# A change to a kernel

A Trainium2 kernel in raw Bass. Each change is traced through the code before it is run; then its result is given, and at the end why.

## The inputs

From the reference program:

~~~python
kernel_name = 'mk_gnn_resnorm_d2_gnn_r32_c5f608'
~~~

The reference program's inputs, by name, type and shape:

~~~text
x: float32 [10000, 512]
src: int32 [5000]
dst: int32 [5000]
edge_attr_512: float32 [5000, 512]
L0_gnn_W: float32 [512, 512]
L0_gnn_b: float32 [512]
L1_gnn_Wq: float32 [512, 512]
L1_gnn_bq: float32 [512]
L1_gnn_Wr: float32 [512, 1536]
L1_gnn_br: float32 [512]
L1_gnn_Wk: float32 [512, 512]
L1_gnn_bk: float32 [512]
L1_gnn_Wv: float32 [512, 512]
L1_gnn_bv: float32 [512]
L1_gnn_Wo: float32 [512, 512]
L1_gnn_bo: float32 [512]
L1_gnn_gamma: float32 [512]
L1_gnn_beta: float32 [512]
~~~

## The kernel

This version passes the check below. Parts that the changes do not touch are left out, as marked.

~~~python
from contextlib import ExitStack
import concourse.bass as bass
from concourse import mybir
F32 = mybir.dt.float32
F32R = mybir.dt.float32r
BF16 = mybir.dt.bfloat16
I32 = mybir.dt.int32
ALU = mybir.AluOpType
ACT = mybir.ActivationFunctionType
AX = mybir.AxisListType
P = 128
N = 10000
E = 5000
D = 512
H = 8
K = D // P
NT = -(-N // P)
NP = NT * P
ET = -(-E // P)
EP = ET * P
BE = 2 * P
NB = EP // BE
# ... lines 23 to 27 left out
WR_EDGE, W0, WR_SRC, WR_DST, WQ, WK, WV, WO = range(8)
# ... lines 29 to 31 left out
HOMES = 12
def wait(eng, sem, count):
    if isinstance(count, int) and count <= 0:
        return
    eng.wait_ge(sem, count)
def wait_alone(eng, sem, count, passed):
    eng.wait_ge(sem, count)
    eng.sem_inc(passed, 1)
def landed(j, s, k, ring):
# ... lines 41 to 47 stand in the diff
    bounds = [head, end] if split is None else [head, split, end]
    for first, last in zip(bounds, bounds[1:]):
# ... lines 50 to 56 stand in the diff
    to = g.x1_homes[i % HOMES][:, 0:n * D].rearrange("p (t d) -> p t d", t=n)
    nc.sync.dma_start(to, g.x1_table[4 * i * P:(4 * i + n) * P, :].rearrange("(t p) d -> p t d", p=P)).then_inc((g.node_in + g.x1_out)[i % HOMES], 16)
class Shared:
    pass
def gnn_kernel(nc, x, dst_in, src_in, eid_in, ea, weights, br, bv, rows, out):
    g = Shared()
    g.x, g.dst_in, g.src_in, g.eid_in, g.ea, g.weights = x, dst_in, src_in, eid_in, ea, weights
    g.br, g.bv, g.rows, g.out = br, bv, rows, out
# ... lines 65 to 71 left out
    g.edge_part = dram("edge_part", [NB, P, K * BE], F32)
    g.sum_table = dram("sum_table", [EP + P, D], F32)
    g.x1_table = dram("x1_table", [NP, D], F32)
    g.coef_table = dram("coef_table", [NB, H, 2 * BE], F32)
    g.msg_table = dram("msg_table", [EP + P, D], F32)
    with ExitStack() as whole:
        def sem(name, ctx=whole):
            return ctx.enter_context(nc.semaphore(name))
# ... lines 80 to 86 left out
        g.node_in = [sem(f"node_rows_in{s}") for s in range(8)]
# ... lines 88 to 90 left out
            g.w_hi = sb(weights_only, "w_hi", [P, NW, K * D], F32R)
            g.w_lo = sb(weights_only, "w_lo", [P, NW, K * D], F32R)
# ... lines 93 to 96 left out
        g.ident = sb(whole, "ident", [P, P])
        g.ones = sb(whole, "ones", [P, P])
# ... lines 99 to 102 left out
        g.edge_idx = sb(whole, "edge_idx", [P, ET, 4], I32)
        g.is_last = sb(whole, "is_last", [P, ET])
        g.br_col = sb(whole, "br_col", [P, K])
        g.bv_col = sb(whole, "bv_col", [P, K])
# ... lines 107 to 111 left out
        def w(half, slot, k, lo=0, n=D):
            return half[:, slot, k * D + lo:k * D + lo + n]
        def product(pe, to, left, right, first, last):
            pe.matmul(to, left[0], right[1], start=first, stop=False)
            pe.matmul(to, left[1], right[0], start=False, stop=False)
            return pe.matmul(to, left[0], right[0], start=False, stop=last)
# ... lines 118 to 124 left out
        g.acc_x = sb(whole, "acc_x", [P, D])
        g.acc_xx = sb(whole, "acc_xx", [P, D])
        g.sum_y = sb(whole, "sum_y", [P, D])
        g.sum_xx = sb(whole, "sum_xx", [P, D])
# ... lines 129 to 132 left out
    sb, sem = g.sb, g.sem
# ... lines 134 to 336 left out
def aggregate_stage(nc, g):
    sb, sem = g.sb, g.sem
    R = 4
    with ExitStack() as ctx:
        ea_rows = sb(ctx, "ea_rows", [P, R, D])
        x_rows = sb(ctx, "x_rows", [P, R, D])
        scaled = sb(ctx, "scaled_rows", [P, 2, D])
        dinv_src = sb(ctx, "dinv_src", [P, R, 1])
# ... lines 345 to 348 left out
        carry = sb(ctx, "count_carry", [ET, 1])
        deg = sb(ctx, "dst_degree", [P, 4, ET])
        ea_hi = sb(ctx, "ea_hi", [P, 2, K, BE], F32R)
        ea_lo = sb(ctx, "ea_lo", [P, 2, K, BE], F32R)
        run = sb(ctx, "run", [P, R, K, P])
        sums = sb(ctx, "sums", [P, 2, D])
        part = sb(ctx, "part", [P, K, BE])
        w_stage = sb(ctx, "w_stage_later", [P, 2, WH])
# ... lines 357 to 363 stand in the diff
        g.row_out = row_out
        r_mm, part_ok, part_out = sem("edge_part_in_psum"), sem("edge_part_ready"), sem("edge_part_out")
        deg_step = sem("dst_degree_step")
        RUNS, ENDS, CARRIED, CARRY_TURNED, COUNTED, TURNED, DEGREES, ROOTS, DINV_DST = 2, 4, 5, 6, 7, 8, 9, 10, 11
        w_in = [sem(f"weights_in{s}") for s in range(2)]
        w_hi_ok, w_lo_ok = sem("later_weights_high"), sem("later_weights_low")
        def by_k(row):
            return row.rearrange("p (k e) -> p k e", k=K)
        with nc.Block() as block:
            @block.gpsimd
            def _(pool):
                def rows_of(table, to, t, i):
                    at = bass.IndirectOffsetOnAxis(ap=g.edge_idx[:, t, i:i + 1], axis=0)
                    return nc.gpsimd.indirect_dma_start(out=to, out_offset=None, in_=table, in_offset=at)
# ... lines 378 to 385 left out
            def _(act):
                act.wait_ge(deg_step, DEGREES)
                nc.scalar.activation(deg[:, 1, :], deg[:, 0, :], ACT.Sqrt).then_inc(deg_step, 1)
                def step(j, s, on):
# ... lines 390 to 520 left out
def node_stage(nc, g):
    sb, sem = g.sb, g.sem
    with ExitStack() as ctx:
        RX = 8
        RS = 4
# ... lines 526 to 542 left out
        ps_t, ps_o = ps[0:2], ps[4:8]
        b_in, b_ok = g.const_in, sem("node_b_ok")
        x_in, rn_in = g.node_in, g.sum_in
        agg_ok = sem("node_agg_ok")
        turned, hi_ok, lo_ok, mm_ok = (sem(n) for n in ("node_turned", "node_high", "node_low", "node_product"))
# ... lines 548 to 554 left out
        with nc.Block() as block:
# ... lines 556 to 652 left out
            def _(pe):
                pe.wait_ge(b_ok, 4)
                def step(j, s, on):
# ... lines 656 to 665 left out
                    if on(3):
# ... lines 667 to 669 left out
                        for k in range(K):
                            tr = pe.transpose(ps_t[h][:, k * P:(k + 1) * P], gr[:, h, k * P:(k + 1) * P], g.ident[:])
                        tr.then_inc(turned, 1)
                sweep(pe, NT, 5, 8, 8, step)
def edge_stage(nc, g):
    sb, sem = g.sb, g.sem
    SN = 4
    with ExitStack() as ctx:
        idx = sb(ctx, "edge_gather_idx", [P, 2, 2], I32)
        idx2 = sb(ctx, "edge_gather_idx2", [P, 2, 1], I32)
        rows = sb(ctx, "edge_rows", [P, 2, 2, D])
        again = sb(ctx, "dst_rows_again", [P, 2, D])
        part = sb(ctx, "part_in", [P, 2, K, BE])
        vt = sb(ctx, "v_turned", [P, 2, K, BE])
        coef = sb(ctx, "coef_all", [P, K, 2, BE])
        carry = sb(ctx, "carry", [P, K])
        q_rows = sb(ctx, "q_rows", [P, 2, D])
        k_rows = sb(ctx, "k_rows", [P, 2, D])
        score = sb(ctx, "score", [P, 2, H])
# ... lines 689 to 692 left out
        expo = sb(ctx, "expo", [H, 2, BE])
        both = sb(ctx, "dst_rows_and_msg", [P, 2, D])
        node = sb(ctx, "node_rows", [P, SN, D])
        bq_row = sb(ctx, "bq_row", [P, D])
        bk_row = sb(ctx, "bk_row", [P, D])
        ps = g.banks(ctx, "pse")
        ps_r, ps_qk, ps_t, ps_o = ps[0:2], ps[2:4], ps[4:6], ps[6:8]
        def scores(b):
            bank = ps_t[1] if isinstance(b, int) and b == NB - 1 else ps_o[1]
            return bank[0:H, 0:BE]
        xt = [h[:, W0, :].rearrange("p (o k e) -> p o k e", o=2, k=K) for h in (g.w_hi, g.w_lo)]
        rt = [h[:, WR_EDGE, 0:K * BE].rearrange("p (k e) -> p k e", k=K) for h in (g.w_hi, g.w_lo)]
        st = [h[:, WR_EDGE, K * BE:].rearrange("p (k e) -> p k e", k=K) for h in (g.w_hi, g.w_lo)]
        def two(banks):
            return [b[:].rearrange("p (m e) -> p m e", m=2) for b in banks]
        const_in, init_ok = g.const_in, sem("edge_init")
        idx_ok, again_idx = sem("edge_idx_ok"), sem("again_idx_ok")
        rows_in = [sem(f"rows_in{s}") for s in range(2)]
        again_in = [sem(f"again_in{s}") for s in range(2)]
        part_in = [sem(f"part_and_starts_in{s}") for s in range(2)]
        turned, x_hi, x_lo = sem("x_turned"), sem("x_high"), sem("x_low")
        r_mm, r_sum, r_hi, r_lo = sem("r_product"), sem("r_summed"), sem("r_high"), sem("r_low")
        q_mm, q_ok, k_mm, k_ok = sem("q_product"), sem("q_rows_ok"), sem("k_product"), sem("k_rows_ok")
        v_mm, v_ok = sem("v_product"), sem("v_ok")
        qk_ok, score_ok, a_t = sem("qk_multiplied"), sem("score_ok"), sem("score_turned")
        gap_ok, exp_ok, cp_ok = sem("gaps_ok"), sem("exp_ok"), sem("coef_ok")
        cp_out, coef_in = sem("coef_stored"), sem("coef_in")
        mul_ok, scan_ok, s_hi, s_lo = sem("v_weighted"), sem("v_summed"), sem("sum_high"), sem("sum_low")
        o_mm, u_ok, m_added, uu_ok, uu_added, xx_ok, xx_added = (sem(n) for n in (
            "o_product", "dst_rows_and_msg_ok", "msg_added", "sums_squared", "sum_squares_added", "dst_rows_squared", "dst_squares_added"))
        u_out = [sem(f"dst_rows_and_msg_out{s}") for s in range(2)]
        g.u_out = u_out
        node_in = sem("node_in")
# ... lines 726 to 731 stand in the diff
            return LAST if isinstance(i, int) and i == NT - 1 else P
        with nc.Block() as block:
            @block.sync
            def _(sp):
                sp.dma_start(bq_row[:], g.rows[1:2, :].to_broadcast([P, D])).then_inc(const_in, 16)
                sp.dma_start(bk_row[:], g.rows[2:3, :].to_broadcast([P, D])).then_inc(const_in, 16)
                def step(j, s, on):
                    if on(4):
                        for q in range(2):
                            sp.wait_ge(u_ok, 2 * (j - 4) + q + 1)
                            sp.dma_start(g.msg_table[bass.ds((j - 4) * BE + q * P, P), :], both[:, q, :]).then_inc(u_out[q], 16)
                    if on(0):
                        if isinstance(j, int) and j == 0:
                            for q in range(2):
                                sp.wait_ge(rows_in[q], 32)
# ... lines 747 to 749 left out
                        sp.dma_start(goes_b[:, s, :], g.goes_row[0:1, bass.ds(j * BE, BE)].to_broadcast([H, BE])).then_inc(part_in[s], 16)
                    if on(2):
                        wait(sp, scan_ok, K * (j - 2))
                        sp.wait_ge(cp_ok, j - 1)
                        c = g.coef_table[bass.ds(j - 2, 1), :, :].rearrange("b h n -> (b h) n")
                        sp.dma_start(c, expo[:].rearrange("h c e -> h (c e)")).then_inc(cp_out, 16)
                        sp.wait_ge(cp_out, 16 * (j - 2) + 16)
                        for half in range(2):
                            of = c.rearrange("(k two) n -> two k n", two=2)[half:half + 1, :, :]
                            sp.dma_start(coef[half * 64:(half + 1) * 64, :, :, :].rearrange("p k c e -> p k (c e)"),
                                         of.to_broadcast([64, K, 2 * BE])).then_inc(coef_in, 16)
                    if on(1):
                        wait(sp, sq_added, SN * (j - 1))
                        for q in range(SN):
                            i = (j - 1) * SN + q
# ... lines 765 to 779 stand in the diff
            @block.gpsimd
            def _(pool):
                nc.gpsimd.memset(carry[:], 0.0).then_inc(init_ok, 1)
                nc.gpsimd.memset(top[:, :, 0:1], 0.0).then_inc(init_ok, 1)
                nc.gpsimd.memset(total[:, :, 0:1], 0.0).then_inc(init_ok, 1)
                def gather(j, q):
                    t = 2 * j + q
                    if not (isinstance(j, int) and j == 0):
                        pool.wait_ge(turned, 4 * (j - 1) + 3 + q)
                    nc.gpsimd.tensor_copy(idx[:, q, 0:1], g.edge_idx[:, bass.ds(t, 1), 1]).then_inc(idx_ok, 1)
                    nc.gpsimd.tensor_copy(idx[:, q, 1:2], g.edge_idx[:, bass.ds(t, 1), 3]).then_inc(idx_ok, 1)
                    wait_alone(pool, idx_ok, 2 * t + 2, g.passed)
# ... lines 792 to 811 stand in the diff
                    if on(4):
                        for q in range(2):
                            t = 2 * (j - 4) + q
                            pool.wait_ge(xx_ok, t + 1)
                            wait(pool, xx_added, t)
                            nc.gpsimd.tensor_tensor(g.sum_xx[:], g.sum_xx[:], again[:, q, :], ALU.add).then_inc(xx_added, 1)
                    if on(3):
                        for q in range(2):
                            t = 2 * (j - 3) + q
                            wait(pool, xx_added, t - 1)
                            nc.gpsimd.tensor_copy(idx2[:, q, :], g.edge_idx[:, bass.ds(t, 1), 3]).then_inc(again_idx, 1)
# ... lines 823 to 829 stand in the diff
                    if not (isinstance(j, int) and j == 0):
                        act.wait_ge(r_mm, j) if o == 0 else act.wait_ge(q_mm, 2 * j)
                    for q in range(2):
                        act.wait_ge(turned, 4 * j + 2 * o + q + 1)
                        nc.scalar.copy(xt[0][:, o, :, q * P:(q + 1) * P], ps_t[q][:].rearrange("p (k e) -> p k e", k=K)).then_inc(x_hi, 1)
                def step(j, s, on):
                    if on(4):
                        for q in range(2):
                            t = 2 * (j - 4) + q
                            act.wait_ge(m_added, t + 1)
                            nc.scalar.activation(ps_o[q][:], both[:, q, :], ACT.Square).then_inc(uu_ok, 1)
                            nc.scalar.activation(again[:, q, :], again[:, q, :], ACT.Square).then_inc(xx_ok, 1)
                    if on(3):
                        act.wait_ge(scan_ok, K * (j - 3) + K)
                        wait(act, o_mm, 2 * (j - 3))
                        nc.scalar.copy(st[0], vt[:, (s - 3) % 2, :, :]).then_inc(s_hi, 1)
                    if on(0):
                        high(j, 0)
                    if on(1):
                        act.wait_ge(r_sum, 2 * j)
                        nc.scalar.copy(rt[0], part[:, (s - 1) % 2, :, :]).then_inc(r_hi, 1)
                    if on(2):
                        act.wait_ge(gap_ok, j - 1)
# ... lines 853 to 860 stand in the diff
                    if on(0):
                        high(j, 1)
                    if on(1):
                        act.wait_ge(v_mm, j)
# ... lines 865 to 871 stand in the diff
                dve.wait_ge(const_in, 80)
                dve.wait_ge(init_ok, 3)
                def low(j, o):
                    for q in range(2):
                        dve.wait_ge(x_hi, 4 * j + 2 * o + q + 1)
                        v.tensor_tensor(xt[1][:, o, :, q * P:(q + 1) * P], ps_t[q][:].rearrange("p (k e) -> p k e", k=K),
                                        xt[0][:, o, :, q * P:(q + 1) * P].bitcast(F32), ALU.subtract).then_inc(x_lo, 1)
                def maxima(b, s):
                    dve.wait_ge(a_t, b + 1)
                    dve.wait_ge(part_in[s], 2 * landed(b, s, 0, 2))
                    m, st0 = top[:, s, :], start_b[:]
                    v.tensor_scalar(st0, goes_b[:, s, :], 1.0, -START, ALU.subtract, ALU.mult).then_inc(mine, 1)
                    dve.wait_ge(mine, MINE * b + 1)
                    v.tensor_tensor_scan(m[:, 1:], st0, scores(b), m[:, 0:1], ALU.add, ALU.max).then_inc(mine, 1)
                    dve.wait_ge(mine, MINE * b + 2)
                    wait(dve, cp_out, 16 * b)
                    v.tensor_copy(top[:, 1 - s, 0:1], m[:, BE:BE + 1])
                    v.tensor_tensor(expo[:, 0, :], m[:, 0:BE], st0, ALU.add).then_inc(mine, 1)
                    dve.wait_ge(mine, MINE * b + 3)
                    v.tensor_tensor(expo[:, 0, :], expo[:, 0, :], m[:, 1:], ALU.subtract)
                    v.tensor_tensor(expo[:, 1, :], scores(b), m[:, 1:], ALU.subtract).then_inc(gap_ok, 1)
                def coefficients(b, s):
                    z = total[:, s, :]
                    dve.wait_ge(exp_ok, b + 1)
                    v.tensor_tensor_scan(z[:, 1:], expo[:, 0, :], expo[:, 1, :], z[:, 0:1], ALU.mult, ALU.add).then_inc(mine, 1)
                    dve.wait_ge(mine, MINE * b + 4)
                    v.tensor_copy(total[:, 1 - s, 0:1], z[:, BE:BE + 1])
                    v.tensor_tensor(expo[:, 0, :], expo[:, 0, :], z[:, 0:BE], ALU.mult)
# ... lines 900 to 930 stand in the diff
                            last = g.is_last[:, bass.ds(t, 1)]
                            dve.wait_ge(o_mm, t + 1)
                            dve.wait_ge(again_in[q], 16 * (j - 4) + 16)
                            wait(dve, u_out[q], 16 * (j - 4))
                            wait(dve, uu_ok, t - 1)
                            v.scalar_tensor_tensor(both[:, q, :], ps_o[q][:], last, again[:, q, :], ALU.mult, ALU.add).then_inc(u_ok, 1)
                            wait(dve, m_added, t)
# ... lines 938 to 947 stand in the diff
                            t = 2 * (j - 4) + q
                            wait(dve, uu_added, t)
                            dve.wait_ge(uu_ok, t + 1)
# ... lines 951 to 991 stand in the diff
                    for q in range(2):
                        i = 4 * j + 2 * o + q
                        pe.wait_ge(rows_in[q], 32 * j + 32)
                        wait(pe, x_lo, i - 1)
                        for k in range(K):
                            tr = pe.transpose(ps_t[q][:, k * P:(k + 1) * P], rows[:, q, o, k * P:(k + 1) * P], g.ident[:])
                        tr.then_inc(turned, 1)
                def by_columns(slots, parts, ms):
                    n = len(slots) * K
                    for m in ms:
                        for i in range(n):
                            slot, k = slots[i // K], i % K
                            mm = g.product(pe, two(ps_r)[m // 2][:, m % 2, :], [g.w(h, slot, k, m * P, P) for h in (g.w_hi, g.w_lo)],
                                           parts(i // K, k), i == 0, i == n - 1)
                    return mm
                def by_rows(to, left, slot):
# ... lines 1008 to 1060 stand in the diff
    RY = 8
    RM = 8
    AHEAD = 6
    PAIR, NORM = 8, 11
    with ExitStack() as ctx:
        more = sb(ctx, "fin_x1_more", [P, HOMES - 8, K * D])
        consts = sb(ctx, "fin_consts", [P, 3, K])
# ... lines 1068 to 1080 left out
        bias = sb(ctx, "fin_bias", [P, RM, 1])
        ps = g.banks(ctx, "psf")
        g.x1_homes = g.x1_homes + [more[:, i, :] for i in range(HOMES - 8)]
        scale = ps[1]
# ... lines 1085 to 1100 left out
        u_ok, sums_ok, tot_ok, var_ok, std_ok, spread_ok, wide_ok, coef_ok = (sem(n) for n in (
            "fin_x_copied", "fin_sums", "fin_totals", "fin_var_ok", "fin_std", "fin_spread_ok", "fin_wide", "fin_coef"))
        u_in = g.sum_in + g.ea_in
        x_in = g.node_in + g.x1_out
# ... lines 1105 to 1165 left out
                def copy(j):
                    i = j // 4
                    act.wait_ge(x_in[i % HOMES], x_before[i % HOMES] + 16 * (i // HOMES + 1))
                    wait(act, sum_ok, j - R + 1)
                    nc.scalar.copy(u(j), x1(j)).then_inc(u_ok, 1)
# ... lines 1171 to 1248 left out
    def padded(rows, n, fill=0):
        to = np.full((n,) + rows.shape[1:], fill, rows.dtype)
# ... lines 1251 to 1272 left out
~~~

## The check

Each version is built for the chip and then run in the instruction-level simulator with its race detector on. The run must end, and the outputs must be finite and agree with the reference within bounds. A version can fail by a data race, a semaphore race, a deadlock, NaN or inf, wrong values, a read of memory that it has not written, or a refusal by the build. The simulator fills memory that was never written with NaN and refuses most reads of bytes that still belong to an earlier tile. The race detector takes semaphore waits and drains, with what follows from them, as order. Queue order serves between TensorE's matmuls and transposes, except in the row-tile case below; on another engine it does not order a compute instruction's write after an earlier compute instruction's read, whatever the distance. It also counts as data races, when nothing orders them, two engines on one PSUM bank and 32-partition quadrant, reads included; two matmuls from different row tiles of one tiling mode into one bank and quadrant; and two Pool instructions in which different Q7 cores both read or both write the same 16 partitions, the cores being counted from each operand's start partition. A wait on an engine's compute instruction covers its earlier compute instructions. Most reads of SBUF or PSUM bytes last written under another tensor's name are refused, padding included.

## Change 1, to the kernel above

~~~diff
--- before.py
+++ after.py
@@ -41,7 +41,7 @@
     if isinstance(j, int):
         return 16 * ((j - k) // ring + 1)
     return (j - s) * (16 // ring) + 16 * ((s - k) // ring + 1)
-def sweep(eng, n, lag, unroll, head, step, split=None):
+def sweep(eng, n, lag, unroll, head, step, split=None, tail=True):
     end = head + (n - head) // unroll * unroll
     for j in range(head):
         step(j, j % unroll, lambda k, of=n, j=j: 0 <= j - k < of)
@@ -50,7 +50,7 @@
         with eng.Fori(0, (last - first) // unroll) as i:
             for s in range(unroll):
                 step(i * unroll + (first + s), s, lambda k, of=n, first=first: first < of)
-    for j in range(end, n + lag):
+    for j in range(end, n + lag) if tail else ():
         step(j, j % unroll, lambda k, of=n, j=j: 0 <= j - k < of)
 def load_x1(nc, g, i):
     n = min(4, NT - 4 * i)
@@ -357,7 +357,7 @@
         ps = g.banks(ctx, "psa")
         ps_ea, ps_x, ps_back, ps_r = ps[0:2], ps[2:4], ps[4:6], ps[6:8]
         ea_in = g.ea_in
-        x_in = [sem(f"x_rows_and_dinv_in{s}") for s in range(R)]
+        x_in = g.x_in = [sem(f"x_rows_and_dinv_in{s}") for s in range(R)]
         scaled_ok, ea_t, x_t = sem("rows_scaled"), sem("ea_transposed"), sem("x_transposed")
         ea_hi_ok, ea_lo_ok, scan_ok, back_ok = (sem(n) for n in ("ea_high", "ea_low", "rows_summed", "sums_turned"))
         row_ok, row_out = sem("sum_rows_ready"), [sem(f"sum_rows_out{s}") for s in range(2)]
@@ -726,6 +726,14 @@
         sq_ok, sq_added, x_added = sem("square_ok"), sem("square_added"), sem("node_added")
         mine = sem("edge_vector_step")
         MINE = 5
+        coef_wide = sem("coef_wide")
+        Z = NB - 1
+        pick = part[0:H, 0, 0:2, :].rearrange("h k (two p) -> h (k two) p", two=2)
+        wide = ps_t + ps_r
+        late = [again, rows[:, :, 0, :], rows[:, :, 1, :]]
+        late_in = [(again_in, 16 * NB - 32), (rows_in, 32 * NB + 16), (g.x_in, 32 * ET // 4 + 16)]
+        late_u = [both, both, k_rows]
+        late_o = [ps_o, ps_qk, ps_o]
         def nodes_up_to(b):
             return min(SN * (b + 1), NT) if isinstance(b, int) else SN * (b + 1)
         def n_nodes(i):
@@ -765,15 +773,31 @@
                             if isinstance(i, int) and i >= NT:
                                 continue
                             sp.dma_start(node[:, q, :], g.x1_table[bass.ds(i * P, P), :]).then_inc(node_in, 16)
-                    if isinstance(j, int) and j == NB:
-                        sp.wait_ge(r_mm, NB)
-                        for i in range(4):
-                            load_x1(nc, g, i)
-                    if isinstance(j, int) and j == NB + 1:
-                        sp.wait_ge(q_mm, 2 * NB)
-                        for i in range(4, 6):
-                            load_x1(nc, g, i)
-                sweep(sp, NB, 4, 2, 6, step)
+                sweep(sp, NB, 4, 2, 6, step, tail=False)
+                def store_u(b):
+                    for q in range(2):
+                        sp.wait_ge(u_ok, 2 * b + q + 1)
+                        sp.dma_start(g.msg_table[b * BE + q * P:b * BE + (q + 1) * P, :], late_u[max(b - Z + 2, 0)][:, q, :]).then_inc(u_out[q], 16)
+                store_u(Z - 3)
+                sp.wait_ge(r_mm, NB)
+                for i in range(4):
+                    load_x1(nc, g, i)
+                sp.wait_ge(scan_ok, K * (Z - 1))
+                sp.wait_ge(cp_ok, Z)
+                c = g.coef_table[Z - 1, :, :]
+                sp.dma_start(c, expo[:].rearrange("h c e -> h (c e)")).then_inc(cp_out, 16)
+                sp.wait_ge(cp_out, 16 * Z)
+                for half in range(2):
+                    of = c.rearrange("(k two) n -> two k n", two=2)[half:half + 1, :, :]
+                    sp.dma_start(coef[half * 64:(half + 1) * 64, :, :, :].rearrange("p k c e -> p k (c e)"), of.to_broadcast([64, K, 2 * BE])).then_inc(coef_in, 16)
+                sp.wait_ge(q_mm, 2 * NB)
+                for i in range(4, 6):
+                    load_x1(nc, g, i)
+                sp.wait_ge(sq_added, SN * Z)
+                for q in range(NT - SN * Z):
+                    sp.dma_start(node[:, q, :], g.x1_table[(SN * Z + q) * P:(SN * Z + q + 1) * P, :]).then_inc(node_in, 16)
+                for b in range(Z - 2, NB):
+                    store_u(b)
                 sp.wait_ge(const_in, 80)
                 for q in range(2):
                     sp.wait_ge(u_out[q], 16 * NB)
@@ -792,20 +816,19 @@
                     for o in range(2):
                         nc.gpsimd.indirect_dma_start(out=rows[:, q, o, :], out_offset=None, in_=g.x1_table,
                                                      in_offset=bass.IndirectOffsetOnAxis(ap=idx[:, q, o:o + 1], axis=0)).then_inc(rows_in[q], 16)
+                def weigh(b):
+                    for q in range(2):
+                        pool.wait_ge(k_ok, 2 * b + q + 1)
+                        nc.gpsimd.tensor_tensor(k_rows[:, q, :], k_rows[:, q, :], q_rows[:, q, :], ALU.mult).then_inc(qk_ok, 1)
                 def step(j, s, on):
                     if on(0):
                         gather(j, 0)
                         gather(j, 1)
                     if on(2):
-                        if not (isinstance(j, int) and j == NB + 1):
-                            for q in range(2):
-                                pool.wait_ge(k_ok, 2 * (j - 2) + q + 1)
-                                nc.gpsimd.tensor_tensor(k_rows[:, q, :], k_rows[:, q, :], q_rows[:, q, :], ALU.mult).then_inc(qk_ok, 1)
+                        weigh(j - 2)
                         pool.wait_ge(node_in, 16 * nodes_up_to(j - 2))
                         for q in range(SN):
                             i = (j - 2) * SN + q
-                            if isinstance(i, int) and i >= NT:
-                                continue
                             wait(pool, x_added, i)
                             r = slice(0, n_nodes(i))
                             nc.gpsimd.tensor_tensor(g.acc_x[r, :], g.acc_x[r, :], node[r, q, :], ALU.add).then_inc(x_added, 1)
@@ -823,7 +846,51 @@
                             wait_alone(pool, again_idx, t + 1, g.passed)
                             nc.gpsimd.indirect_dma_start(out=again[:, q, :], out_offset=None, in_=g.x1_table,
                                                          in_offset=bass.IndirectOffsetOnAxis(ap=idx2[:, q, :], axis=0)).then_inc(again_in[q], 16)
-                sweep(pool, NB, 4, 2, 6, step)
+                sweep(pool, NB, 4, 2, 6, step, tail=False)
+                def add_nodes(b):
+                    pool.wait_ge(node_in, 16 * nodes_up_to(b))
+                    for i in range(SN * b, nodes_up_to(b)):
+                        pool.wait_ge(x_added, i)
+                        n = slice(0, n_nodes(i))
+                        nc.gpsimd.tensor_tensor(g.acc_x[n, :], g.acc_x[n, :], node[n, i - SN * b, :], ALU.add).then_inc(x_added, 1)
+                def take_node_squares(b, dst_squares):
+                    for i in range(SN * b, nodes_up_to(b)):
+                        pool.wait_ge(sq_ok, i + 1)
+                        pool.wait_ge(sq_added, i)
+                        pool.wait_ge(xx_added, dst_squares)
+                        n = slice(0, n_nodes(i))
+                        nc.gpsimd.tensor_tensor(g.sum_xx[n, :], g.sum_xx[n, :], node[n, i - SN * b, :], ALU.subtract).then_inc(sq_added, 1)
+                def add_dst_squares(b, rows_of, nodes):
+                    for q in range(2):
+                        t = 2 * b + q
+                        pool.wait_ge(xx_ok, t + 1)
+                        pool.wait_ge(xx_added, t)
+                        pool.wait_ge(sq_added, nodes)
+                        nc.gpsimd.tensor_tensor(g.sum_xx[:], g.sum_xx[:], rows_of[:, q, :], ALU.add).then_inc(xx_added, 1)
+                weigh(Z - 1)
+                add_nodes(Z - 1)
+                add_dst_squares(Z - 3, again, SN * (Z - 1))
+                for i in range(3):
+                    for q in range(2):
+                        t = 2 * (Z - 2 + i) + q
+                        if i == 0:
+                            pool.wait_ge(xx_added, t - 1)
+                        elif i == 1:
+                            pool.wait_ge(turned, 4 * NB)
+                        nc.gpsimd.indirect_dma_start(out=late[i][:, q, :], out_offset=None, in_=g.x1_table,
+                                                     in_offset=bass.IndirectOffsetOnAxis(ap=g.edge_idx[:, t, 3:4], axis=0)).then_inc(late_in[i][0][q], 16)
+                pool.wait_ge(r_lo, NB - 1)
+                nc.gpsimd.affine_select(out=pick, in_=g.ones[0:H, :].unsqueeze(1).to_broadcast([H, K, P]), compare_op=ALU.is_ge, fill=0.0, base=0,
+                                        pattern=[[P, K], [1, P]], channel_multiplier=-(D // H)).then_inc(init_ok, 1)
+                pool.wait_ge(init_ok, 4)
+                nc.gpsimd.affine_select(out=pick, in_=pick, compare_op=ALU.is_ge, fill=0.0, base=D // H - 1,
+                                        pattern=[[-P, K], [-1, P]], channel_multiplier=D // H).then_inc(init_ok, 1)
+                weigh(Z)
+                take_node_squares(Z - 1, 2 * (Z - 2))
+                add_nodes(Z)
+                take_node_squares(Z, 2 * (Z - 2))
+                for i in range(3):
+                    add_dst_squares(Z - 2 + i, late[i], NT)
             @block.scalar
             def _(act):
                 def high(j, o):
@@ -853,8 +920,6 @@
                         nc.scalar.activation(expo[:], expo[:], ACT.Exp, scale=float(D // H) ** -0.5).then_inc(exp_ok, 1)
                         for q in range(SN):
                             i = (j - 2) * SN + q
-                            if isinstance(i, int) and i >= NT:
-                                continue
                             act.wait_ge(x_added, i + 1)
                             r = slice(0, n_nodes(i))
                             nc.scalar.activation(node[r, q, :], node[r, q, :], ACT.Square).then_inc(sq_ok, 1)
@@ -865,7 +930,43 @@
                         wait(act, s_lo, j - 2)
                         for m in range(K):
                             nc.scalar.activation(vt[:, (s - 1) % 2, m, :], two(ps_r)[m // 2][:, m % 2, :], ACT.Identity, bias=g.bv_col[:, m:m + 1]).then_inc(v_ok, 1)
-                sweep(act, NB, 4, 2, 6, step)
+                sweep(act, NB, 4, 2, 6, step, tail=False)
+                def squares(b, u, rows_of, to):
+                    for q in range(2):
+                        act.wait_ge(m_added, 2 * b + q + 1)
+                        nc.scalar.activation(to[q][:], u[:, q, :], ACT.Square).then_inc(uu_ok, 1)
+                        nc.scalar.activation(rows_of[:, q, :], rows_of[:, q, :], ACT.Square).then_inc(xx_ok, 1)
+                def exponents(b):
+                    act.wait_ge(gap_ok, b + 1)
+                    nc.scalar.activation(expo[:], expo[:], ACT.Exp, scale=float(D // H) ** -0.5).then_inc(exp_ok, 1)
+                def node_squares(b):
+                    for i in range(SN * b, nodes_up_to(b)):
+                        act.wait_ge(x_added, i + 1)
+                        n = slice(0, n_nodes(i))
+                        nc.scalar.activation(node[n, i - SN * b, :], node[n, i - SN * b, :], ACT.Square).then_inc(sq_ok, 1)
+                def sum_high(b):
+                    act.wait_ge(scan_ok, K * b + K)
+                    act.wait_ge(o_mm, 2 * b)
+                    nc.scalar.copy(st[0], vt[:, b % 2, :, :]).then_inc(s_hi, 1)
+                squares(Z - 3, both, again, ps_o)
+                exponents(Z - 1)
+                node_squares(Z - 1)
+                act.wait_ge(r_sum, 2 * NB)
+                nc.scalar.copy(rt[0], part[:, Z % 2, :, :]).then_inc(r_hi, 1)
+                sum_high(Z - 2)
+                exponents(Z)
+                act.wait_ge(v_mm, NB)
+                act.wait_ge(s_lo, Z - 1)
+                for m in range(K):
+                    nc.scalar.activation(vt[:, Z % 2, m, :], two(ps_r)[m // 2][:, m % 2, :], ACT.Identity, bias=g.bv_col[:, m:m + 1]).then_inc(v_ok, 1)
+                sum_high(Z - 1)
+                squares(Z - 2, late_u[0], late[0], late_o[0])
+                node_squares(Z)
+                for m in range(K):
+                    act.wait_ge(scan_ok, K * Z + m + 1)
+                    nc.scalar.copy(rt[0][:, m, :], vt[:, Z % 2, m, :]).then_inc(s_hi, 1)
+                squares(Z - 1, late_u[1], late[1], late_o[1])
+                squares(Z, late_u[2], late[2], late_o[2])
             @block.vector
             def _(dve):
                 v = nc.vector
@@ -900,31 +1001,48 @@
                     v.reciprocal(start_b[:], z[:, 1:]).then_inc(mine, 1)
                     dve.wait_ge(mine, MINE * b + 5)
                     v.tensor_tensor(expo[:], expo[:], start_b[:].unsqueeze(1).to_broadcast([H, 2, BE]), ALU.mult).then_inc(cp_ok, 1)
-                def sums_of_v(b, s):
+                def weigh_v(b, s):
                     dve.wait_ge(coef_in, 32 * b + 32)
                     dve.wait_ge(v_ok, K * b + K)
                     v.tensor_tensor(vt[:, s, :, :], vt[:, s, :, :], coef[:, :, 1, :], ALU.mult).then_inc(mul_ok, 1)
                     dve.wait_ge(mul_ok, 2 * b + 1)
-                    for m in range(K):
-                        v.tensor_tensor_scan(vt[:, s, m, :], coef[:, m, 0, :], vt[:, s, m, :], carry[:, m:m + 1], ALU.mult, ALU.add).then_inc(scan_ok, 1)
+                def scan_v(s, m):
+                    v.tensor_tensor_scan(vt[:, s, m, :], coef[:, m, 0, :], vt[:, s, m, :], carry[:, m:m + 1], ALU.mult, ALU.add).then_inc(scan_ok, 1)
+                def keep_carry(b, s):
                     dve.wait_ge(scan_ok, K * b + K)
                     v.tensor_copy(carry[:], vt[:, s, :, BE - 1]).then_inc(mul_ok, 1)
-                def add_q(b):
-                    for q in range(2):
-                        dve.wait_ge(q_mm, 2 * b + q + 1)
-                        wait(dve, qk_ok, 2 * (b - 1) + q + 1)
-                        v.tensor_tensor(q_rows[:, q, :], ps_qk[q][:], bq_row[:], ALU.add).then_inc(q_ok, 1)
+                def sums_of_v(b, s):
+                    weigh_v(b, s)
+                    for m in range(K):
+                        scan_v(s, m)
+                    keep_carry(b, s)
+                def sum_low(b, s):
+                    dve.wait_ge(s_hi, b + 1)
+                    v.tensor_tensor(st[1], vt[:, s, :, :], st[0].bitcast(F32), ALU.subtract).then_inc(s_lo, 1)
+                def add_q(b, q):
+                    dve.wait_ge(q_mm, 2 * b + q + 1)
+                    wait(dve, qk_ok, 2 * (b - 1) + q + 1)
+                    v.tensor_tensor(q_rows[:, q, :], ps_qk[q][:], bq_row[:], ALU.add).then_inc(q_ok, 1)
+                def add_k(b, q):
+                    dve.wait_ge(k_mm, 2 * b + q + 1)
+                    v.tensor_tensor(k_rows[:, q, :], ps_qk[q][:], bk_row[:], ALU.add).then_inc(k_ok, 1)
+                def sum_scores(b, q):
+                    dve.wait_ge(qk_ok, 2 * b + q + 1)
+                    wait(dve, a_t, b)
+                    v.tensor_reduce(score[:, q, :], k_rows[:, q, :].rearrange("p (h d) -> p h d", h=H), AX.X, ALU.add).then_inc(score_ok, 1)
+                def add_part(b, s):
+                    r = part[:, s, :, :]
+                    dve.wait_ge(r_mm, b + 1)
+                    dve.wait_ge(part_in[s], 2 * landed(b, s, 0, 2))
+                    for h in range(2):
+                        v.tensor_tensor(r[:, 2 * h:2 * h + 2, :], two(ps_r)[h], r[:, 2 * h:2 * h + 2, :], ALU.add).then_inc(r_sum, 1)
+                def r_low(b, s):
+                    dve.wait_ge(r_hi, b + 1)
+                    v.tensor_tensor(rt[1], part[:, s, :, :], rt[0].bitcast(F32), ALU.subtract).then_inc(r_lo, 1)
                 def step(j, s, on):
-                    final = isinstance(j, int) and j == NB
                     if on(2):
                         for q in range(2):
-                            t = 2 * (j - 2) + q
-                            dve.wait_ge(k_mm, t + 1)
-                            v.tensor_tensor(k_rows[:, q, :], ps_qk[q][:], bk_row[:], ALU.add).then_inc(k_ok, 1)
-                        if isinstance(j, int) and j == NB + 1:
-                            for q in range(2):
-                                dve.wait_ge(k_ok, 2 * (j - 2) + q + 1)
-                                v.tensor_tensor(k_rows[:, q, :], k_rows[:, q, :], q_rows[:, q, :], ALU.mult).then_inc(qk_ok, 1)
+                            add_k(j - 2, q)
                     if on(4):
                         for q in range(2):
                             t = 2 * (j - 4) + q
@@ -938,10 +1056,7 @@
                             v.scalar_tensor_tensor(g.sum_y[:], ps_o[q][:], last, g.sum_y[:], ALU.mult, ALU.add).then_inc(m_added, 1)
                     if on(2):
                         for q in range(2):
-                            t = 2 * (j - 2) + q
-                            dve.wait_ge(qk_ok, t + 1)
-                            wait(dve, a_t, j - 2)
-                            v.tensor_reduce(score[:, q, :], k_rows[:, q, :].rearrange("p (h d) -> p h d", h=H), AX.X, ALU.add).then_inc(score_ok, 1)
+                            sum_scores(j - 2, q)
                     if on(4):
                         dve.wait_ge(sq_added, nodes_up_to(j - 3))
                         for q in range(2):
@@ -951,41 +1066,112 @@
                             v.tensor_tensor(g.acc_xx[:], g.acc_xx[:], ps_o[q][:], ALU.add).then_inc(uu_added, 1)
                     if on(3):
                         sums_of_v(j - 3, (s - 3) % 2)
-                        dve.wait_ge(s_hi, j - 2)
-                        v.tensor_tensor(st[1], vt[:, (s - 3) % 2, :, :], st[0].bitcast(F32), ALU.subtract).then_inc(s_lo, 1)
-                    r = part[:, (s - 1) % 2, :, :]
+                        sum_low(j - 3, (s - 3) % 2)
                     if on(1):
-                        dve.wait_ge(r_mm, j)
-                        dve.wait_ge(part_in[(s - 1) % 2], 2 * landed(j, s, 1, 2))
-                        for h in range(2):
-                            v.tensor_tensor(r[:, 2 * h:2 * h + 2, :], two(ps_r)[h], r[:, 2 * h:2 * h + 2, :], ALU.add).then_inc(r_sum, 1)
+                        add_part(j - 1, (s - 1) % 2)
                     if on(2):
                         maxima(j - 2, s)
                     if on(0):
                         low(j, 0)
                     if on(1):
-                        dve.wait_ge(r_hi, j)
-                        v.tensor_tensor(rt[1], r, rt[0].bitcast(F32), ALU.subtract).then_inc(r_lo, 1)
-                    if final:
-                        add_q(j - 1)
+                        r_low(j - 1, (s - 1) % 2)
                     if on(2):
                         coefficients(j - 2, s)
-                    if on(1) and not final:
-                        add_q(j - 1)
+                    if on(1):
+                        for q in range(2):
+                            add_q(j - 1, q)
                     if on(0):
                         low(j, 1)
                     if on(2):
                         for q in range(SN):
                             i = (j - 2) * SN + q
-                            if isinstance(i, int) and i >= NT:
-                                continue
                             dve.wait_ge(sq_ok, i + 1)
                             wait(dve, sq_added, i)
                             if q == 0:
                                 wait(dve, uu_added, 2 * (j - 4) + 2)
                             rows_of = slice(0, n_nodes(i))
                             v.tensor_tensor(g.acc_xx[rows_of, :], g.acc_xx[rows_of, :], node[rows_of, q, :], ALU.add).then_inc(sq_added, 1)
-                sweep(dve, NB, 4, 2, 6, step)
+                sweep(dve, NB, 4, 2, 6, step, tail=False)
+                def add_rows(b, q, o, rows_of, rows_sem, rows_count, to):
+                    t = 2 * b + q
+                    dve.wait_ge(o_mm, t + 1)
+                    dve.wait_ge(rows_sem[q], rows_count)
+                    if to is k_rows:
+                        dve.wait_ge(score_ok, 2 * NB)
+                    else:
+                        dve.wait_ge(u_out[q], 16 * b)
+                        dve.wait_ge(uu_ok, t - 1)
+                    v.scalar_tensor_tensor(to[:, q, :], o[q][:], g.is_last[:, t:t + 1], rows_of[:, q, :], ALU.mult, ALU.add).then_inc(u_ok, 1)
+                def add_messages(b, q, o):
+                    t = 2 * b + q
+                    dve.wait_ge(m_added, t)
+                    v.scalar_tensor_tensor(g.sum_y[:], o[q][:], g.is_last[:, t:t + 1], g.sum_y[:], ALU.mult, ALU.add).then_inc(m_added, 1)
+                def add_sum_squares(b, q, o):
+                    t = 2 * b + q
+                    dve.wait_ge(uu_added, t)
+                    dve.wait_ge(uu_ok, t + 1)
+                    v.tensor_tensor(g.acc_xx[:], g.acc_xx[:], o[q][:], ALU.add).then_inc(uu_added, 1)
+                def late_rows(i, q):
+                    add_rows(Z - 2 + i, q, late_o[i], late[i], late_in[i][0], late_in[i][1], late_u[i])
+                    add_messages(Z - 2 + i, q, late_o[i])
+                for q in range(2):
+                    add_k(Z - 1, q)
+                for q in range(2):
+                    add_rows(Z - 3, q, ps_o, again, again_in, 16 * (Z - 2), both)
+                    add_messages(Z - 3, q, ps_o)
+                for q in range(2):
+                    sum_scores(Z - 1, q)
+                dve.wait_ge(sq_added, SN * (Z - 1))
+                for q in range(2):
+                    add_sum_squares(Z - 3, q, ps_o)
+                maxima(Z - 1, (Z - 1) % 2)
+                weigh_v(Z - 2, Z % 2)
+                scan_v(Z % 2, 0)
+                add_part(Z, Z % 2)
+                scan_v(Z % 2, 1)
+                r_low(Z, Z % 2)
+                add_q(Z, 0)
+                scan_v(Z % 2, 2)
+                add_q(Z, 1)
+                scan_v(Z % 2, 3)
+                keep_carry(Z - 2, Z % 2)
+                coefficients(Z - 1, (Z - 1) % 2)
+                for q in range(2):
+                    add_k(Z, q)
+                sum_low(Z - 2, Z % 2)
+                for q in range(2):
+                    sum_scores(Z, q)
+                maxima(Z, Z % 2)
+                weigh_v(Z - 1, (Z - 1) % 2)
+                coefficients(Z, Z % 2)
+                for m in range(K):
+                    scan_v((Z - 1) % 2, m)
+                keep_carry(Z - 1, (Z - 1) % 2)
+                late_rows(0, 0)
+                sum_low(Z - 1, (Z - 1) % 2)
+                late_rows(0, 1)
+                for q in range(2):
+                    add_sum_squares(Z - 2, q, late_o[0])
+                def last_low(m):
+                    dve.wait_ge(s_hi, Z + m + 1)
+                    v.tensor_tensor(rt[1][:, m, :], vt[:, Z % 2, m, :], rt[0][:, m, :].bitcast(F32), ALU.subtract).then_inc(s_lo, 1)
+                dve.wait_ge(v_ok, K * NB)
+                dve.wait_ge(mul_ok, 2 * Z)
+                for m in range(K):
+                    to = vt[:, Z % 2, m, :]
+                    dve.wait_ge(coef_wide, m + 1)
+                    v.tensor_tensor(to, to, wide[m][:, BE:], ALU.mult).then_inc(mul_ok, 1)
+                    dve.wait_ge(mul_ok, 2 * Z + m + 1)
+                    v.tensor_tensor_scan(to, wide[m][:, 0:BE], to, carry[:, m:m + 1], ALU.mult, ALU.add).then_inc(scan_ok, 1)
+                    if m >= 1:
+                        last_low(m - 1)
+                last_low(K - 1)
+                for i in (1, 2):
+                    for q in range(2):
+                        late_rows(i, q)
+                for i in (1, 2):
+                    for q in range(2):
+                        add_sum_squares(Z - 2 + i, q, late_o[i])
             @block.tensor
             def _(pe):
                 def turn(j, o):
@@ -1008,53 +1194,84 @@
                     for k in range(K):
                         mm = g.product(pe, to, left(k), [g.w(h, slot, k) for h in (g.w_hi, g.w_lo)], k == 0, k == K - 1)
                     return mm
-                def turn_scores(j):
-                    pe.wait_ge(score_ok, 2 * (j - 2) + 2)
-                    wait(pe, uu_added, 2 * j - 6)
-                    for q in range(2):
-                        tr = pe.transpose(scores(j - 2)[:, q * P:(q + 1) * P], score[:, q, :], g.ident[:])
+                def turn_scores(b):
+                    pe.wait_ge(score_ok, 2 * b + 2)
+                    wait(pe, uu_added, 2 * b - 2)
+                    for q in range(2):
+                        tr = pe.transpose(scores(b)[:, q * P:(q + 1) * P], score[:, q, :], g.ident[:])
                     tr.then_inc(a_t, 1)
-                def messages(j, q):
-                    wait(pe, uu_added, 2 * (j - 4) + q + 1)
+                def messages(b, q):
+                    wait(pe, uu_added, 2 * (b - 1) + q + 1)
                     if q == 0:
-                        pe.wait_ge(s_lo, j - 2)
-                    elif isinstance(j, int) and j > NB:
-                        pe.wait_ge(gap_ok, NB - 1)
+                        pe.wait_ge(s_lo, b + 1)
                     else:
-                        pe.wait_ge(gap_ok, j - 1)
+                        pe.wait_ge(gap_ok, b + 2)
                     by_rows(ps_o[q][:], lambda k: [h[:, k, q * P:(q + 1) * P] for h in st], WO).then_inc(o_mm, 1)
-                def keys(j):
-                    for q in range(2):
-                        pe.wait_ge(q_ok, 2 * (j - 1) + q + 1)
-                        by_rows(ps_qk[q][:], lambda k: [h[:, k, q * P:(q + 1) * P] for h in rt], WK).then_inc(k_mm, 1)
+                def keys(b, q):
+                    pe.wait_ge(q_ok, 2 * b + q + 1)
+                    by_rows(ps_qk[q][:], lambda k: [h[:, k, q * P:(q + 1) * P] for h in rt], WK).then_inc(k_mm, 1)
+                def queries(b, q):
+                    wait(pe, k_ok, 2 * (b - 1) + q + 1)
+                    by_rows(ps_qk[q][:], lambda k: [h[:, 1, k, q * P:(q + 1) * P] for h in xt], WQ).then_inc(q_mm, 1)
+                def left_x(o, k):
+                    return [h[:, o, k, :] for h in xt]
+                def left_r(o, k):
+                    return [h[:, k, :] for h in rt]
                 def step(j, s, on):
-                    final = isinstance(j, int) and j == NB
                     if on(1):
                         pe.wait_ge(x_lo, 4 * j)
                         wait(pe, v_ok, K * (j - 1))
-                        by_columns([WR_SRC, WR_DST], lambda o, k: [h[:, o, k, :] for h in xt], range(K)).then_inc(r_mm, 1)
+                        by_columns([WR_SRC, WR_DST], left_x, range(K)).then_inc(r_mm, 1)
                     if on(2):
-                        turn_scores(j)
+                        turn_scores(j - 2)
                     if on(0):
                         turn(j, 0)
                     if on(1):
                         for q in range(2):
-                            wait(pe, k_ok, 2 * (j - 2) + q + 1)
-                            by_rows(ps_qk[q][:], lambda k: [h[:, 1, k, q * P:(q + 1) * P] for h in xt], WQ).then_inc(q_mm, 1)
-                    if final:
-                        pe.wait_ge(r_lo, j)
-                        keys(j)
+                            queries(j - 1, q)
                     if on(3):
-                        messages(j, 0)
-                        messages(j, 1)
+                        messages(j - 3, 0)
+                        messages(j - 3, 1)
                     if on(0):
                         turn(j, 1)
                     if on(1):
                         pe.wait_ge(r_lo, j)
-                        by_columns([WV], lambda o, k: [h[:, k, :] for h in rt], range(K)).then_inc(v_mm, 1)
-                        if not final:
-                            keys(j)
-                sweep(pe, NB, 3, 2, 6, step)
+                        by_columns([WV], left_r, range(K)).then_inc(v_mm, 1)
+                        for q in range(2):
+                            keys(j - 1, q)
+                sweep(pe, NB, 3, 2, 6, step, tail=False)
+                pe.wait_ge(x_lo, 4 * NB)
+                pe.wait_ge(v_ok, K * Z)
+                by_columns([WR_SRC, WR_DST], left_x, range(0, 2))
+                turn_scores(Z - 1)
+                by_columns([WR_SRC, WR_DST], left_x, range(2, K)).then_inc(r_mm, 1)
+                for q in range(2):
+                    queries(Z, q)
+                pe.wait_ge(r_lo, NB)
+                for q in range(2):
+                    keys(Z, q)
+                by_columns([WV], left_r, range(0, 2))
+                turn_scores(Z)
+                by_columns([WV], left_r, range(2, K)).then_inc(v_mm, 1)
+                for q in range(2):
+                    messages(Z - 2, q)
+                pe.wait_ge(init_ok, 5)
+                pe.wait_ge(cp_ok, NB)
+                for m in range(K):
+                    if m == 2:
+                        pe.wait_ge(v_ok, K * NB)
+                    pe.matmul(wide[m][:], pick[:, m, :], expo[:].rearrange("h c e -> h (c e)"), start=True, stop=True).then_inc(coef_wide, 1)
+                pe.wait_ge(s_lo, Z)
+                pe.wait_ge(k_ok, 2 * NB)
+                for q in range(2):
+                    by_rows(late_o[1][q][:], lambda k: [h[:, k, q * P:(q + 1) * P] for h in st], WO).then_inc(o_mm, 1)
+                pe.wait_ge(uu_added, 2 * (Z - 1))
+                for k in range(K):
+                    pe.wait_ge(s_lo, Z + k + 1)
+                    for q in range(2):
+                        mm = g.product(pe, late_o[2][q][:], [h[:, k, q * P:(q + 1) * P] for h in rt], [g.w(h, WO, k) for h in (g.w_hi, g.w_lo)], k == 0, k == K - 1)
+                        if k == K - 1:
+                            mm.then_inc(o_mm, 1)
 def finish_stage(nc, g):
     sb, sem = g.sb, g.sem
     R = 8
~~~

### Trace

1. Diff in order.
   - `sweep` gains `tail`; `g.x_in` exposes four semaphores.
   - New names: `coef_wide`, `Z`, `pick` (slot 0 of `part`), `wide` = `ps_t + ps_r`, and the `late*` lists.
   - SP: the tail is written out (u stores, x1 loads, the block 18 coefficient round trip, node loads).
   - Pool: `weigh`, `add_nodes`, `take_node_squares` into `sum_xx`, six late gathers, and the build of `pick`.
   - Act: the tail is written out, with the last sums going to `rt[0]`.
   - DVE: helpers are split out and the tail is reordered. Block 19 multiplies and scans from `wide`.
   - PE: helpers now take a block number. The tail has split column products, four `wide` matmuls and late messages.

2. Constants. N=10000 gives NT=79. E=5000 gives ET=40 and EP=5120, so with BE=256, NB=20 and Z=19. `sweep(..., 4, 2, 6, step, tail=False)` has end = 6 + 14 = 20, so j runs 0..19. At j=19 the stages reach `on(4)` b=15, `on(3)` b=16, `on(2)` b=17, `on(1)` b=18 and `on(0)` b=19. The tails therefore owe b=16..19, 17..19, 18..19 and 19, and the written tails start at `Z - 3` = 16, `Z - 2` = 17, `Z - 1` = 18 and `Z` = 19. The coverage matches.

3. SP tail. `store_u(16)` picks `late_u[0]`. Block 17 picks 0, block 18 picks 1 and block 19 picks 2 (`k_rows`). The coefficient store waits `scan_ok` 72 and `cp_ok` 19, and then `cp_out` 304, the counts that j=20 used before. Nodes load after `sq_added` 76, three of them (76, 77, 78). Nothing here is short.

4. Pool counts. `add_dst_squares(16, again, 72)` needs `sq_added` 72, which DVE reaches at j=19 with b=17 (i=68..71). It leaves `xx_added` at 34. `take_node_squares(18, 34)` is then met and raises `sq_added` to 76. After `add_nodes(19)` the second call reaches 79, and the later dst squares wait for 79. Both Pool writers of `sum_xx` thus wait on each other's count. The sign change (subtracting from `sum_xx` instead of adding to `acc_xx`) depends on the finish stage, whose deciding lines are left out.

5. Late gathers. Does `again` get overwritten while it is read? For t=34 and 35 the waits are `xx_added` 33 and 34. Those follow Act's squaring of `again`, which itself follows `m_added`, so the block 16 reads are over. The count `16 * NB - 32` = 288 is 18 transfers, and b=17 is the eighteenth. `rows` is reused after `turned` 80, the total of 4 per block over 20 blocks; its count is 656. These close.

6. `pick` lies in `part` slot 0, while block 19 uses slot 1. The last reader of slot 0 is `r_low(18, 0)`, giving `r_lo` 19, and Pool waits `NB - 1` = 19. The two selects are joined by `init_ok` 4, and PE waits 5. The matmul contracts 8 partitions, with 128 outputs by 512 columns of fp32, one whole bank. That is legal under the Trainium skill's PSUM page, which allows one output up to one bank.

7. `k_rows` and `ps_qk`. Can `add_k(19)` overwrite `k_rows` before block 18's scores are reduced? `k_mm` 39 comes from `keys(19, 0)`, after `turn_scores(18)` on PE, which waits `score_ok` 38. It is ordered. `queries(19, q)` waits `k_ok` 37 and 38, and `add_q(19, q)` waits `qk_ok` 37 and 38. These close.

8. PE's score transposes. The function has `pe.wait_ge(score_ok, 2 * b + 2)` and `wait(pe, uu_added, 2 * b - 2)`. The old form was `2 * j - 6` with b = j-2, the same value.
   - b=17 (loop j=19): `uu_added` 32, reached by `on(4)` b=15 on DVE.
   - b=18: `uu_added` 34.
   - b=19: `uu_added` 36.

   Is each count available before DVE itself waits for the transpose?

9. DVE order in the tail:
   - `add_k(18)`, `add_rows`/`add_messages(16)`, `sum_scores(18)`;
   - `add_sum_squares(Z - 3, q, ps_o)`: t=32 and 33, so `uu_added` goes 32 → 34;
   - `maxima(18)`, which waits `a_t` 19. PE needed 34, so this passes;
   - `weigh_v(17)`, the scans, `add_part(19)`, `r_low(19)`, `add_q(19)`, `coefficients(18)`, `add_k(19)`, `sum_low(17)`, `sum_scores(19)`;
   - `maxima(Z, Z % 2)`, which begins `dve.wait_ge(a_t, b + 1)`, that is `a_t` 20;
   - only later, after `late_rows(0, 1)`, `add_sum_squares(Z - 2, q, late_o[0])`, which would give 35 and 36.

10. Who else could raise `uu_added`? The only `.then_inc(uu_added, 1)` in the printed stage are the DVE loop's one and the one in `add_sum_squares`, both on DVE. Before `maxima(19)` the total is 2 × 17 = 34. The wait helper skips only counts at or below zero, so 36 is a real wait. PE reaches it between `by_columns([WV], left_r, range(0, 2))` and the second half. No transpose of block 19 is issued before it, so `a_t` stays at 19.

11. Could DVE get past by another way? `a_t` is raised only in `turn_scores`, once per block, so 20 requires block 19. DVE takes its instructions in order (the Trainium skill's TensorE page calls its queue strict FIFO), so the block 17 square sum cannot pass the blocked `maxima(19)`. PE cannot go round either: `messages(17, q)`, which block 17's late rows need (`o_mm` 35), stand after `turn_scores(19)` on PE. The circle is PE on `uu_added` 36, DVE on `a_t` 20. The old order had `on(4)` for b=17 before `maxima` at j=21, which supplied 36.

12. Other places before that point. Splitting `by_columns` at m=2 keeps each m's group complete and each pair of m in its own bank, so the start flag clears no open sum. `scores(18)` sits in `ps_o[1]` after `uu_added` 34, so block 16's squares have been read from it. `scores(19)` sits in `ps_t[1]`, whose last `low` reads precede `x_lo` 80, waited at the tail's start. Act's `rt[0]` copy for block 19 follows `r_sum` 40, and so `r_mm` 20, which comes after PE's block 18 reads of `rt`. No race shows ahead of the stop.

13. Weighing. The counts for gathers, stores, `pick` and rows all close as far as printed. The circle between `turn_scores(19)` and `maxima(19)` does not depend on timing: 34 is the most that `uu_added` can hold there, against a required 36. The run is expected to stop there on every schedule, before any output is compared.

Verdict before the run: it deadlocks (chance of passing: 3 in 100).

### Result

The version deadlocked.

~~~text
DeadlockException: Deadlock detected!
simulate(): machine quiescent with 41 timeline(s) still parked — deadlock:
  core 0 I-4995: parked on SemWait { wait: SyncWait { sync_type: semaphore, id: 222, ant_name: Some("dst_rows_and_msg_ok"), wait_mode: sem_ge_imm, wait_value: Some(35), wait_reg: None }, receive_overhead_ns: 0 }
  core 0 I-5621: parked on SemWait { wait: SyncWait { sync_type: semaphore, id: 231, ant_name: Some("square_ok"), wait_mode: sem_ge_imm, wait_value: Some(77), wait_reg: None }, receive_overhead_ns: 8 }
  core 0 I-5992: parked on SemWait { wait: SyncWait { sync_type: semaphore, id: 212, ant_name: Some("gaps_ok"), wait_mode: sem_ge_imm, wait_value: Some(20), wait_reg: None }, receive_overhead_ns: 8 }
  core 0 I-6831: parked on SemWait { wait: SyncWait { sync_type: semaphore, id: 211, ant_name: Some("score_turned"), wait_mode: sem_ge_imm, wait_value: Some(20), wait_reg: None }, receive_overhead_ns: 11 }
  core 0 I-8950: parked on SemWait { wait: SyncWait { sync_type: semaphore, id: 225, ant_name: Some("sum_squares_added"), wait_mode: sem_ge_imm, wait_value: Some(36), wait_reg: None }, receive_overhead_ns: 29 }
[cut]
~~~

## Trying a fix

Steps 9 to 11 found it: I-8950 is `turn_scores(Z)` on `sum_squares_added` 36, I-6831 is `maxima(Z, Z % 2)` on `score_turned` 20; the message is cut. Block 19's scores use `ps_t[1]`, already freed by `x_lo` 80, so the `ps_o[1]` wait must be skipped for them.

~~~diff
--- before.py
+++ after.py
@@ -1197,5 +1197,6 @@
                 def turn_scores(b):
                     pe.wait_ge(score_ok, 2 * b + 2)
-                    wait(pe, uu_added, 2 * b - 2)
+                    if not (isinstance(b, int) and b == Z):
+                        wait(pe, uu_added, 2 * b - 2)
                     for q in range(2):
                         tr = pe.transpose(scores(b)[:, q * P:(q + 1) * P], score[:, q, :], g.ident[:])
~~~

With `score_ok` 40 alone, `turn_scores(Z)` can raise `a_t` to 20, and `maxima(Z, Z % 2)` goes on to the block 17 squares. `messages(Z - 2, q)` needs only `uu_added` 33 and 34, and the later overwrite of `ps_t[1]` by `wide[1]` waits `cp_ok` 20. The main risk is a race or a wrong sum hidden until now behind the stop, above all the node squares subtracted from `sum_xx`, whose use is left out. Chance of passing: 82 in 100.

The patched version passed the check.

The run confirms that the stop is gone and that the outputs agree; the patched version was not run on a chip. The patch cures the fault: it takes away only a wait for a bank that block 19's scores do not use, gives up no overlap and leaves the rest of the change in place. The forecast's "needs only `uu_added` 33 and 34" is too narrow: `messages(Z - 2, q)` also waits for `s_lo` 18 and, at q = 1, `gap_ok` 19.

## Why change 1 failed

A wait can be met only if its count can be raised without what the waiting engine has still to issue; the code alone shows that here. Before the change, PE issued block 17's messages at j=20, and DVE's `on(4)` squares at j=21 came before `maxima(19)`. On a chip the waits would also never be met, since VectorE's queue is strict FIFO and matmuls keep program order (the Trainium skill's TensorE page).

The trace in hindsight. The verdict was right, and steps 9 to 11 decided it. The patched version keeps the late gathers, `pick`, the `k_rows` reuse and the bank use, and its run in the simulator showed no fault in them. Step 4 left the sign change on `sum_xx` to the unseen finish stage; the pass shows that the values agree within the bounds.

To carry over. When a loop tail is unrolled and reordered by hand, recheck each wait kept inside a shared helper: total what the engines that raise its count can have raised before any of them waits, directly or through another engine, for something that the waiting engine issues only later, and check whether the guarded bank is still the one used.
